# A change to a kernel

A Trainium2 kernel in raw Bass. Each change is traced through the code before it is run; then its result is given, and at the end why.

## The inputs

From the reference program:

~~~python
kernel_name = 'mk_conv_attn_hybrid_d4_conv_nchw1024_r4_e5d30c'
~~~

The reference program's inputs, by name, type and shape:

~~~text
x: float32 [8, 256, 16, 16]
L0_conv_theta_w: float32 [128, 256]
L0_conv_theta_b: float32 [128]
L0_conv_phi_w: float32 [128, 256]
L0_conv_phi_b: float32 [128]
L0_conv_g_w: float32 [128, 256]
L0_conv_g_b: float32 [128]
L0_conv_wz_w: float32 [256, 128]
L0_conv_wz_b: float32 [256]
L0_conv_bn_gamma: float32 [256]
L0_conv_bn_beta: float32 [256]
L1_conv_w1: float32 [64, 256, 1, 1]
L1_conv_peg_w: float32 [64, 1, 3, 3]
L1_conv_peg_b: float32 [64]
L1_conv_w2: float32 [64, 64, 3, 3]
L1_conv_w3: float32 [256, 64, 1, 1]
L1_conv_bn1_g: float32 [64]
L1_conv_bn1_b: float32 [64]
L1_conv_bn1_m: float32 [64]
L1_conv_bn1_v: float32 [64]
L1_conv_bn2_g: float32 [64]
L1_conv_bn2_b: float32 [64]
L1_conv_bn2_m: float32 [64]
L1_conv_bn2_v: float32 [64]
L1_conv_bn3_g: float32 [256]
L1_conv_bn3_b: float32 [256]
L1_conv_bn3_m: float32 [256]
L1_conv_bn3_v: float32 [256]
L2_attn_w_in: float32 [256, 768]
L2_attn_b_in: float32 [768]
L2_attn_w_out: float32 [256, 256]
L2_attn_b_out: float32 [256]
L2_ffn_weight: float32 [256, 256]
L3_attn_w_q: float32 [256, 256]
L3_attn_w_k: float32 [256, 256]
L3_attn_w_v: float32 [256, 256]
L3_attn_w_o: float32 [256, 256]
L3_ffn_We: float32 [8, 256, 256]
L3_ffn_be: float32 [8, 256]
L3_ffn_Wr: float32 [8, 256]
L3_ffn_br: float32 [8]
L3_ffn_Wo: float32 [256, 256]
L3_ffn_bo: float32 [256]
~~~

## The kernel

This version passes the check below. Parts that the changes do not touch are left out, as marked.

~~~python
from contextlib import ExitStack
import concourse.bass as bass
from concourse import mybir
F32 = mybir.dt.float32
BF16 = mybir.dt.bfloat16
I32 = mybir.dt.int32
ALU = mybir.AluOpType
ACT = mybir.ActivationFunctionType
AX = mybir.AxisListType
P = 128
BATCH, CH, IMG = 8, 256, 16
PIX = IMG * IMG
TOK = BATCH * PIX
NC2 = CH // P
INTER = 128
# ... lines 16 to 18 left out
PAD = IMG + 2
HEADS, DH = 16, 16
GROUPS = 4
EXPERTS = 8
SLOT = 32
# ... lines 24 to 31 left out
def columns(*fields):
    at, out = 0, {}
    for name, width in fields:
# ... lines 35 to 37 left out
FIX, FIX_N = columns(("ident", P), ("ones", P), ("stack", P), ("tie", 2 * EXPERTS),
                     ("low_half", 1), ("half_sign", 1), ("half_shift", 1), ("minus_half", 2))
FIXB, FIXB_N = columns(("ident", P), ("tri0", 4 * P), ("tri1", 2 * P))
# ... lines 41 to 46 left out
WT, WT_N = columns(("in0", NC2 * 3 * CH), ("out0", NC2 * CH), ("in1", NC2 * 3 * CH), ("out1", NC2 * CH),
                   ("tern", NC2 * CH), ("bv0", CH), ("bo0", CH), ("bq0", NC2), ("bk0", NC2))
WM, WM_N = columns(("We", NC2 * EXPERTS * CH), ("Wr", NC2 * EXPERTS), ("Wo", NC2 * CH), ("be", CH), ("bo", NC2),
                   ("br", 2 * EXPERTS))
UNITS = 3 * GROUPS
RING = 6
# ... lines 53 to 58 stand in the diff
K_PARTS = (0, 1, 0, 1, 2, 0)
STACK = DH * len(Q_PARTS)
MAX_ROWS = PARTS_OF_MAX * HEADS // GROUPS
MAX_AT, BIAS_AT = STACK, STACK + MAX_ROWS
# ... lines 63 to 68 stand in the diff
    out += [("O1", g, 3 * g + LAG + 4) for g in range(GROUPS)]
    out += [("OX", g, 3 * g + LAG + 6) for g in range(GROUPS)]
# ... lines 71 to 102 stand in the diff
    kind, n = piece[0], piece[3]
    out = []
    if kind in JOBS:
        out += [(f"bank_full{bank}", 1), (f"bank_drained{bank}", 1)]
    if kind == "O1":
        out += [(f"bank_full{6 + n % 2}", 1), (f"bank_drained{6 + n % 2}", 1)]
# ... lines 109 to 116 stand in the diff
class Counts:
    def __init__(self):
        self.bank, self.after, self.total = {}, {}, {}
        jobs = 0
        for p in in_order("tensor"):
# ... lines 122 to 127 left out
    def add(self, piece, signalled):
# ... lines 129 to 131 left out
COUNTS = Counts()
def build(nc, x_in, fix_in, fixb_in, bias_in, w0_in, w1_in, wt_in, wm_in, parts_dram, out):
    ctx = ExitStack()
    with ctx:
        def sb(name, shape, dt=F32, c=ctx):
            return c.enter_context(nc.sbuf_tensor(name, shape, dt))
        def sem(name):
            return ctx.enter_context(nc.semaphore(name))
# ... lines 140 to 144 left out
        X = sb("X", [P, 2 * BATCH, CH])
        def F(name, lo=0, n=None):
            at, w = FIX[name]
            return fix[:, at + lo:at + lo + (w - lo if n is None else n)]
        def FB(name, lo=0, n=None):
            at, w = FIXB[name]
            return fixb[:, at + lo:at + lo + (w - lo if n is None else n)]
        def T(name, lo=0, n=None):
            at, w = WT[name]
            return wt[:, at + lo:at + lo + (w - lo if n is None else n)]
        def M(name, lo=0, n=None):
            at, w = WM[name]
            return wm[:, at + lo:at + lo + (w - lo if n is None else n)]
        fix_loaded = sem("fix_loaded")
        fixb_loaded = sem("fixb_loaded")
        w0_loaded = sem("w0_loaded")
        w1_loaded = sem("w1_loaded")
        x_loaded = [sem(f"x_loaded{q}") for q in range(4)]
        wt_loaded = sem("wt_loaded")
# ... lines 164 to 169 stand in the diff
            w0 = eb("w0", [P, W0_N])
            w1 = eb("w1", [P, W1_N])
            xc = eb("xc", [P, NC2, TOK])
            z = eb("z", [P, NC2, TOK])
            x1 = eb("x1", [P, NC2, TOK])
# ... lines 175 to 181 left out
            at = eb("at", [P, 4, PIX])
# ... lines 183 to 278 left out
            def _(sp):
                sp.dma_start(w0[:], w0_in).then_inc(w0_loaded, 16)
# ... lines 281 to 286 left out
                sp.dma_start(fix[:], fix_in).then_inc(fix_loaded, 16)
                sp.dma_start(w1[:], w1_in).then_inc(w1_loaded, 16)
                sp.dma_start(fixb[:], fixb_in.bitcast(BF16)).then_inc(fixb_loaded, 16)
                sp.dma_start(wt[:], wt_in).then_inc(wt_loaded, 16)
                sp.dma_start(wm[:], wm_in).then_inc(wm_loaded, 16)
            @block.gpsimd
            def _(pool):
                pool.memset(hp1[:], 0.0).then_inc(padded_zero, 1)
                pool.memset(hp2[:], 0.0).then_inc(padded_zero, 1)
                pool.wait_ge(fix_loaded, 16)
                pool.wait_ge(bn_ve, 3)
# ... lines 298 to 303 stand in the diff
                        .then_inc(z_pow, 1)
                def add_x(o, n):
                    q = QUARTERS[n]
                    pool.wait_ge(z_scaled, 4 * o + n + 1)
                    x_ = x1[:, o, q * QUART:(q + 1) * QUART]
                    pool.tensor_tensor(x_, x_, xc[:, o, q * QUART:(q + 1) * QUART], ALU.add).then_inc(x1_by_pool, 1)
# ... lines 310 to 410 left out
            def _(act):
                act.wait_ge(w0_loaded, 16)
                for q in range(4):
                    act.wait_ge(theta_done, q + 1)
                    act.activation(th[:, q * QUART:(q + 1) * QUART], ps[:, q, :], ACT.Identity,
                                   bias=A0("theta_b")).then_inc(theta_out, 1)
                act.wait_ge(phi_done, 1)
                act.activation(ph[:, :], ps[:, 4, :], ACT.Identity, bias=A0("phi_b")).then_inc(phi_out, 1)
# ... lines 419 to 421 left out
                act.activation(sc[:].rearrange("p n b m -> p (n b m)"), sc[:].rearrange("p n b m -> p (n b m)"), ACT.Exp,
                               scale=float(INTER) ** -0.5).then_inc(exped, 1)
                act.wait_ge(turned, 2)
                act.activation(at[:, 2:4, :].rearrange("p a n -> p (a n)"), ps[:, 1, :], ACT.Copy).then_inc(turned_out_act, 1)
                yb = ys[:, :].rearrange("p (h k r n) -> p h r k n", h=2, k=2, r=2)
                for hb in range(2):
                    act.wait_ge(y_done, hb + 1)
                    for par in range(2):
                        act.activation(yb[:, hb, par], ps[:, 2 + 2 * par + hb, :].rearrange("p (k n) -> p k n", k=2),
                                       ACT.Copy).then_inc(y_out, 1)
                def z_to_sbuf(o, q):
                    act.wait_ge(z_done, 4 * o + q + 1)
                    act.activation(z[:, o, q * QUART:(q + 1) * QUART], ps[:, (6 + 4 * o + q) % 8, :], ACT.Identity,
                                   bias=A0("wz_b", o, 1)).then_inc(z_out, 1)
                def scale_z(o, n):
                    sl = slice(QUARTERS[n] * QUART, (QUARTERS[n] + 1) * QUART)
                    act.wait_ge(z_affine, o + 1)
                    act.activation(x1[:, o, sl], z[:, o, sl], ACT.Identity, scale=z_a[:, o:o + 1],
                                   bias=z_b[:, o:o + 1]).then_inc(z_scaled, 1)
# ... lines 441 to 457 left out
                for k in range(1, 4):
# ... lines 459 to 464 left out
                    if k < 3:
                        for q in range(4):
                            sl = slice(q * QUART, (q + 1) * QUART)
                            act.wait_ge(conv_done, 4 * k + q + 1)
                            act.activation(h[:, sl], ps[:, 4 * (2 - k) + q, :], ACT.Relu, bias=bnb[k - 1],
                                           scale=aff_a[k - 1]).then_inc(relu_out, 1)
# ... lines 471 to 480 left out
            def _(dve):
# ... lines 482 to 527 left out
                dve.tensor_tensor(sc3, sc3, sc_inv[:].unsqueeze(2).broadcast_to(wide), ALU.mult).then_inc(weights_ready, 1)
                for tap in range(9):
                    op = dve.tensor_scalar(dwq[:, tap, :], F("stack"), pegq[:, tap:tap + 1], None, ALU.mult)
                op.then_inc(wq_ready, 1)
                dve.wait_ge(turned, 1)
                dve.tensor_copy(at[:, 0:2, :].rearrange("p a n -> p (a n)"), ps[:, 0, :]).then_inc(turned_out_dve, 1)
                for k, v_ in enumerate(("v1", "v2", "v3")):
                    dve.tensor_scalar(inv_ve[k], A1(v_), EPS, None, ALU.add).then_inc(bn_ve, 1)
# ... lines 536 to 547 left out
                dve.wait_ge(wt_loaded, 16)
# ... lines 549 to 563 left out
                def variance(o):
                    settle(dve.bn_aggr(zmv[:, o, :], zst[:, o].rearrange("p a n -> p (a n)")))
                    dve.tensor_scalar(z_ve[:, o:o + 1], zmv[:, o, 1:2], EPS, None, ALU.add).then_inc(z_var, 1)
                def affine_z(o):
# ... lines 568 to 571 left out
                    dve.tensor_tensor(z_b[:, c], A0("beta", o, 1), z_t[:, c], ALU.subtract).then_inc(z_affine, 1)
# ... lines 573 to 600 left out
                def scale_of(k, n, acc_scale=None):
# ... lines 602 to 611 left out
                    dve.tensor_tensor(facn[k], fac[k], F("low_half"), ALU.mult).then_inc(scale_ready, 1)
# ... lines 613 to 618 left out
                dve.tensor_reduce(gmax[0], maxes[0], AX.X, ALU.max).then_inc(max_ready, 1)
# ... lines 620 to 622 left out
                for q in range(4):
# ... lines 624 to 627 left out
                    dve.scalar_tensor_tensor(lo3[:, :, sl], r1[:, :, sl], ROUND_1, hi3[:, :, sl],
                                             ALU.subtract, ALU.subtract).then_inc(parts_ready, 1)
                dve.wait_ge(padded_zero, 2)
                for k in range(1, 4):
# ... lines 632 to 642 left out
                    dve.tensor_reduce(gmax[k], maxes[k], AX.X, ALU.max).then_inc(max_ready, 1)
                    scale_of(k, 1, scl[0] if k == 1 else None)
                    affine_of(k)
                    for q in range(4):
# ... lines 647 to 651 left out
                        if k == 3:
                            dve.tensor_tensor(hq3[:, sl], n1[:, sl], n256[:, sl], ALU.add).then_inc(parts_ready, 1)
                        else:
                            dst = (hp1 if k == 1 else hp2)[:, 2 * q:2 * q + 2, 1:1 + IMG, 1:1 + IMG]
                            shape = "p (b h w) -> p b h w"
                            dve.tensor_tensor(dst, n1[:, sl].rearrange(shape, b=2, h=IMG),
                                              n256[:, sl].rearrange(shape, b=2, h=IMG), ALU.add).then_inc(parts_ready, 1)
                for q in range(4):
                    sl = slice(q * QUART, (q + 1) * QUART)
                    for o in range(NC2):
                        n = 2 * q + o
                        dve.wait_ge(conv_done, 12 + n + 1)
                        dve.scalar_tensor_tensor(pre[:, o, sl], ps[:, (4 + n) % 8, :], aff_a[2][:, o:o + 1], x1[:, o, sl],
                                                 ALU.mult, ALU.add).then_inc(res_added, 1)
# ... lines 666 to 669 left out
        with ExitStack() as c2:
            def lb(name, shape, dt=F32):
                return sb(name, shape, dt, c2)
            xn = lb("xn", [P, 2, 2, CH])
            xnT = lb("xnT", [P, 2, NC2, PIX])
            xnT3 = lb("xnT3", [P, 2, NC2, PIX])
            xt = lb("xt", [P, 2, 2, CH])
            spare = lb("spare", [P, 1])
            stats = lb("stats", [P, 2, 2, 6])
            mv = lb("mv", [P, 2, 2, 2])
# ... lines 680 to 691 stand in the diff
            OT = lb("OT", [P, 2, PIX])
            oinv = lb("oinv", [P, 2, 2, 4])
            attn = lb("attn", [P, 2, CH])
            attnT = lb("attnT", [P, NC2, PIX])
            lg = lb("lg", [P, 6, 2, EXPERTS])
            l1 = lb("l1", [P, 3, 2])
            gate = lb("gate", [P, 2, EXPERTS])
            gateT = lb("gateT", [EXPERTS, 2, P])
            acc = lb("acc", [P, 2, CH])
            accT = lb("accT", [P, NC2, PIX])
            res = lb("res", [P, 2, NC2, PIX])
# ... lines 703 to 716 stand in the diff
            def drained(eng, piece, less=0):
                wait(eng, f"bank_drained{bank_number(piece)}", piece, less)
            def bank(piece):
                return ps[:, COUNTS.bank[piece], :]
            def drain(piece):
                return sems[f"bank_drained{COUNTS.bank[piece]}"]
            def flat(ap):
                return ap.rearrange("p a n -> p (a n)")
            def which(stage):
                return stage % 2
            def normT(stage, batch):
                return xnT3[:, batch % 2] if stage == 3 else xnT[:, which(stage)]
# ... lines 729 to 737 stand in the diff
                return slice(0, BIAS_AT + (BIAS_ROWS if stage == 0 else 0))
            def sync_piece(sp, piece):
# ... lines 740 to 759 stand in the diff
                    wait(sp, "out_stored", before(piece))
                    drained(sp, piece)
                    sp.dma_start(out[OUT_LEAD + batch:OUT_LEAD + batch + 1, :, :].rearrange("b (c p) n -> p (b c) n", p=P),
                                 res[:, batch % 2]).then_inc(sems["out_stored"], 16)
            def pool_piece(pool, piece):
                kind, stage, batch, n = piece
                if kind == "LNa":
                    wait(pool, "var_ready", piece)
                    pool.tensor_tensor(rstd[:, which(stage)], ve[:, which(stage)], F("minus_half"), ALU.pow)\
                        .then_inc(sems["rstd_ready"], 1)
                if kind == "XB":
                    wait(pool, "xn_ready", ("LNb", stage, batch, 0))
# ... lines 772 to 798 stand in the diff
                mm = None
                def turn4(src):
                    for c in range(NC2):
                        for t in range(2):
                            mm = pe.transpose(d[:, c * PIX + t * P:c * PIX + (t + 1) * P],
# ... lines 804 to 812 left out
                def toks(w, wstep, w_at, src, width=CH):
                    for t in range(2):
                        for c in range(NC2):
                            mm = pe.matmul(d[:, t * width:(t + 1) * width], src[:, c, t * P:(t + 1) * P],
                                           w[:, c * wstep + w_at:c * wstep + w_at + width],
                                           start=(c == 0), stop=(c == 1))
                    return mm
                if kind == "T":
                    wait(pe, "xn_ready", ("LNb", stage, batch, 0))
# ... lines 822 to 827 stand in the diff
                    else:
# ... lines 829 to 834 stand in the diff
                    r = rows_of(0) if stage == 0 else slice(0, STACK)
# ... lines 836 to 842 stand in the diff
                                  FB("tri1").rearrange("p (j n) -> p j n", j=2), start=True, stop=False,
# ... lines 844 to 853 stand in the diff
                                       start=True, stop=True)
                if kind == "X":
                    g, part = n // 3, n % 3
# ... lines 857 to 862 stand in the diff
                    pe.matmul(d.rearrange("p (j n) -> p j n", n=width)[:, :, 0:P], FB("tri0", 0, P),
# ... lines 864 to 871 stand in the diff
                    drained(pe, ("X", stage, batch, 3 * n))
                    drained(pe, ("X", stage, batch, 3 * n + 1))
                    if n == 0:
# ... lines 875 to 888 stand in the diff
                if kind == "OX":
                    drained(pe, ("O1", stage, batch, n))
                    for t in range(2):
                        mm = pe.transpose(d[:, t * P:(t + 1) * P], OT[:, n % 2, t * P:(t + 1) * P], F("ident"))
                if kind == "AT":
                    drained(pe, ("OX", stage, batch, GROUPS - 1))
                    mm = turn4(attn)
                if kind == "PR":
                    drained(pe, ("AT", stage, batch, 0))
# ... lines 898 to 903 stand in the diff
                        mm = toks(M("Wr"), EXPERTS, 0, normT(stage, batch), EXPERTS)
                if kind == "GT":
                    wait(pe, "gates_ready", ("RT", stage, batch, 3))
                    for t in range(2):
                        mm = pe.transpose(d[0:EXPERTS, t * P:(t + 1) * P], gate[:, t, :], F("ident"))
                if kind == "GB":
                    drained(pe, ("GT", stage, batch, 0))
# ... lines 911 to 918 left out
                if kind == "CT":
                    drained(pe, ("E", stage, batch, 7))
                    drained(pe, ("E", stage, batch, 3))
                    mm = turn4(acc)
                if kind == "FO":
                    drained(pe, ("CT", stage, batch, 0))
# ... lines 925 to 931 left out
                if kind in JOBS:
                    mm.then_inc(sems[f"bank_full{COUNTS.bank[piece]}"], 1)
            def scalar_piece(act, piece):
                kind, stage, batch, n = piece
                par = batch % 2
                def copy_out(dst):
                    act.activation(dst, bank(piece), ACT.Copy).then_inc(drain(piece), 1)
                if kind == "T":
                    full(act, piece)
                    full(act, {3: ("E", 3, batch - 2, 7), 1: ("FF", 1, batch - 1, 0)}.get(stage, ("V", stage, batch - 1, 0)))
                    copy_out(flat(normT(stage, batch)))
# ... lines 943 to 963 stand in the diff
                    full(act, piece)
                    pt_free(act, piece)
                    act.activation(PT[:, n % PT_RING, :], bank(piece), ACT.Exp).then_inc(drain(piece), 1)
                if kind == "O1":
                    full(act, piece)
                    full(act, earlier_unit("OX", stage, batch, n, 2, GROUPS))
                    act.activation(OT[:, n % 2, :], ps[:, 6 + n % 2, 0:PIX], ACT.Copy)\
                        .then_inc(sems[f"bank_drained{6 + n % 2}"], 1)
# ... lines 972 to 975 left out
                if kind == "RT" and n == 0:
                    wait(act, "router_shifted", ("R", stage, batch, 0))
                    act.activation(lg[:, 5], lg[:, 1], ACT.Exp).then_inc(sems["router_exp"], 1)
                if kind == "GT":
                    full(act, piece)
                    act.activation(flat(gateT), bank(piece)[0:EXPERTS, 0:2 * P], ACT.Copy).then_inc(drain(piece), 1)
# ... lines 982 to 989 left out
                if kind == "FO":
                    full(act, piece)
                    wait(act, "out_stored", before(piece, 2))
                    for o in range(NC2):
                        op = act.activation(res[:, par, o, :], bank(piece)[:, o * PIX:(o + 1) * PIX], ACT.Identity,
# ... lines 995 to 1002 stand in the diff
                local = [0]
                def settle(ins):
                    local[0] += 1
                    ins.then_inc(sems["dve_step"], 1)
                    wait(dve, "dve_step", piece, settled(piece) - local[0])
# ... lines 1008 to 1011 left out
                if kind == "LNa":
                    if stage % 2:
                        drained(dve, ("PR", stage - 1, batch, 0))
# ... lines 1015 to 1022 left out
                    dve.tensor_tensor(ve[:, m], ve[:, m], mv[:, m, :, 1], ALU.add).then_inc(sems["var_ready"], 1)
                if kind == "LNb":
                    wait(dve, "rstd_ready", ("LNa", stage, batch, 0))
                    full(dve, ("T", stage, batch - 1, 0))
                    for t in range(2):
# ... lines 1028 to 1040 stand in the diff
                        else:
                            op = dve.tensor_copy(dst, src)
                    op.then_inc(drain(piece), 1)
                if kind == "S":
                    full(dve, piece)
                    g, part = n // 3, n % 3
                    w_ = P if part == 0 else PIX
                    group = nmax[:, par, g]
# ... lines 1049 to 1055 stand in the diff
                    first, second = (nparts[:, n % 2, :, r] for r in range(PARTS_OF_MAX))
                    settle(dve.tensor_copy(first, nmax[:, par, n]))
                    dve.tensor_tensor(second, nmax[:, par, n], first, ALU.subtract).then_inc(sems["max_split"], 1)
                if kind == "OX":
                    full(dve, piece)
# ... lines 1061 to 1064 left out
                    dve.tensor_tensor(attn[:, :, 4 * DH * n:4 * DH * (n + 1)].rearrange("p t (j d) -> p t j d", j=4),
                                      o4[:, :, :, 0:DH], oinv[:, n % 2].unsqueeze(3).broadcast_to([P, 2, 4, DH]),
                                      ALU.mult).then_inc(drain(piece), 1)
                if kind in ("PR", "FF"):
                    full(dve, piece)
                    if kind == "PR" and stage == 0:
                        wait(dve, "x_biased", ("XB", 0, batch, 0))
# ... lines 1072 to 1074 left out
                    dve.tensor_tensor(flat(xt[:, par]) if stage == 2 else old, bank(piece), old, ALU.add)\
                       .then_inc(drain(piece), 1)
                L, D, C, one, two, E = (lg[:, k] for k in range(6))
# ... lines 1078 to 1085 left out
                if kind == "R":
                    full(dve, piece)
                    dve.tensor_tensor(L, bank(piece)[:, 0:2 * EXPERTS].rearrange("p (t e) -> p t e", t=2),
                                      M("br").rearrange("p (t e) -> p t e", t=2), ALU.add).then_inc(drain(piece), 1)
                    drained(dve, piece)
                    settle(dve.tensor_reduce(l1[:, 0, :], L, AX.X, ALU.max))
                    dve.tensor_tensor(D, L, wide(l1[:, 0, :]), ALU.subtract).then_inc(sems["router_shifted"], 1)
                if kind == "RT" and n == 0:
                    wait(dve, "router_shifted", ("R", stage, batch, 0))
# ... lines 1095 to 1101 left out
                if kind == "RT" and n == 3:
                    wait(dve, "router_exp", ("RT", stage, batch, 0))
# ... lines 1104 to 1107 left out
                    dve.tensor_tensor(gate[:], one, wide(m), ALU.mult).then_inc(sems["gates_ready"], 1)
                if kind == "E":
                    t, e = n // 4, n % 4
                    if e == 0:
                        drained(dve, ("GB", stage, batch, 0))
                    else:
                        drained(dve, ("E", stage, batch, n - 1))
                    full(dve, piece)
                    for k in range(2):
                        op = dve.scalar_tensor_tensor(acc[:, t, :], bank(piece)[:, k * CH:(k + 1) * CH],
                                                      gate[:, t, 2 * e + k:2 * e + k + 1], acc[:, t, :], ALU.mult, ALU.add)
                        if k == 0:
                            settle(op)
                    op.then_inc(drain(piece), 1)
                assert local[0] == settled(piece), piece
# ... lines 1123 to 1170 stand in the diff
def bf16_bits(np, v):
    u = np.ascontiguousarray(v, np.float32).view(np.uint32)
    return ((u + 0x7FFF + (u >> 16 & 1)) >> 16).astype(np.uint16)
def _fixed(np):
    fix = np.zeros((P, FIX_N), np.float32)
# ... lines 1176 to 1196 left out
    def parts(v):
# ... lines 1198 to 1203 left out
    first = 2.0 ** -(2.0 ** -(np.log2(HEADS) - 3))
# ... lines 1205 to 1207 left out
    bias = np.zeros((BIAS_ROWS, 2, HEADS, PIX), np.float32)
# ... lines 1209 to 1211 left out
def kernel(**inputs):
# ... lines 1213 to 1224 left out
    def pack(layout, total, **parts):
        buf = np.zeros((P, total), f32)
        for name, a in parts.items():
            at, n = layout[name]
# ... lines 1229 to 1256 left out
    fix, fixb, bias = _fixed(np)
# ... lines 1258 to 1267 left out
~~~

## The check

Each version is built for the chip and then run in the instruction-level simulator with its race detector on. The run must end, and the outputs must be finite and agree with the reference within bounds. A version can fail by a data race, a semaphore race, a deadlock, NaN or inf, wrong values, a read of memory that it has not written, or a refusal by the build. The simulator fills memory that was never written with NaN and refuses most reads of bytes that still belong to an earlier tile.

## Change 1, to the kernel above

~~~diff
--- before.py
+++ after.py
@@ -53,6 +53,7 @@
 OUT_LEAD = 0
 BODY = 12
 PT_RING = 6
+STACKS = 3
 LAG = 6
 PARTS_OF_MAX = 2
 Q_PARTS = (0, 0, 1, 1, 0, 2)
@@ -63,6 +64,7 @@
 BIAS_ROWS = 6
 def attention():
     out = [("S", u, u) for u in range(UNITS)]
+    out += [("MS", g, 3 * g + 2) for g in range(GROUPS)]
     out += [("M", g, 3 * g + 4) for g in range(GROUPS)]
     out += [("X", u, u + LAG) for u in range(UNITS)]
     out += [("O0", g, 3 * g + LAG + 3) for g in range(GROUPS)]
@@ -71,32 +73,33 @@
     return out
 LONG = ("V", "PR", "FF", "E")
 FLOW = {
-    0: (("LNa", 0, 0, -17), ("LNb", 0, 0, -15), ("XB", 0, 0, -13), ("T", 0, 0, -14), ("Q", 0, 0, -12),
-        ("SPLIT", 0, 0, -11), ("K", 0, 0, -10), ("SPLIT", 0, 1, -9), ("LOAD", 0, 0, -6), ("LOAD", 0, 1, -6),
-        ("V", 0, 0, -5), ("AT", 0, 0, 22), ("PR", 0, 0, 24), ("LNa", 1, 0, 26), ("LNb", 1, 0, 27),
-        ("T", 1, 0, 28), ("FF", 1, 0, 30)),
-    2: (("LNa", 2, 0, -17), ("LNb", 2, 0, -15), ("T", 2, 0, -14), ("Q", 2, 0, -12), ("SPLIT", 2, 0, -11),
-        ("K", 2, 0, -10), ("SPLIT", 2, 1, -9), ("LOAD", 2, 0, -6), ("LOAD", 2, 1, -6), ("V", 2, 0, -5),
-        ("AT", 2, 0, 22), ("PR", 2, 0, 23),
+    0: (("LNa", 0, 0, -21), ("LNb", 0, 0, -19), ("XB", 0, 0, -17), ("T", 0, 0, -18), ("Q", 0, 0, -16),
+        ("SPLIT", 0, 0, -15), ("K", 0, 0, -15), ("SPLIT", 0, 1, -14), ("LOAD", 0, 0, -11), ("LOAD", 0, 1, -10),
+        ("V", 0, 0, -10), ("PAD", 0, 0, -9), ("AT", 0, 0, 22), ("PR", 0, 0, 23), ("LNa", 1, 0, 24), ("LNb", 1, 0, 25),
+        ("T", 1, 0, 27), ("FF", 1, 0, 29)),
+    2: (("LNa", 2, 0, -21), ("LNb", 2, 0, -19), ("T", 2, 0, -18), ("Q", 2, 0, -16),
+        ("SPLIT", 2, 0, -15), ("K", 2, 0, -15), ("SPLIT", 2, 1, -14), ("LOAD", 2, 0, -11), ("LOAD", 2, 1, -10),
+        ("V", 2, 0, -10), ("AT", 2, 0, 22), ("PR", 2, 0, 23),
         ("LNa", 3, 0, 24), ("LNb", 3, 0, 25), ("T", 3, 0, 26), ("R", 3, 0, 27), ("RT", 3, 0, 27),
-        ("RT", 3, 1, 28), ("RT", 3, 2, 29), ("RT", 3, 3, 30), ("GT", 3, 0, 31), ("E", 3, 0, 31),
-        ("GB", 3, 0, 32), ("E", 3, 1, 32), ("E", 3, 2, 33), ("E", 3, 3, 34), ("E", 3, 4, 35), ("E", 3, 5, 36),
-        ("E", 3, 6, 37), ("E", 3, 7, 38), ("CT", 3, 0, 40), ("FO", 3, 0, 41)),
+        ("RT", 3, 1, 28), ("RT", 3, 2, 29), ("RT", 3, 3, 30), ("GT", 3, 0, 31),
+        ("GB", 3, 0, 32), ("E", 3, 0, 33), ("E", 3, 1, 34), ("E", 3, 2, 35), ("E", 3, 3, 36), ("E", 3, 4, 37),
+        ("E", 3, 5, 39), ("E", 3, 6, 40), ("E", 3, 7, 41), ("CT", 3, 0, 43), ("FO", 3, 0, 45)),
 }
-BEGINS = {0: [BODY * b for b in range(BATCH)], 2: [BODY * (BATCH + b) for b in range(BATCH)]}
+BODIES = [(0, b) for b in range(BATCH)] + [(2, b) for b in range(BATCH)]
+def body(stage, batch):
+    return BODIES.index((stage - stage % 2, batch))
 def in_order(engines):
     out = []
-    for s in (0, 2):
-        for b, begin in enumerate(BEGINS[s]):
-            for k, (kind, n, step) in enumerate(attention()):
-                group = 0 if engines == "tensor" or kind in ("S", "M") else 2
-                out.append(((begin + step, group, s, 0, -b, k), (kind, s, b, n)))
-            for k, (kind, stage, n, step) in enumerate(FLOW[s]):
-                place = (step, 1) if engines == "tensor" else (step + 1, 1) if kind in LONG else (step, 2)
-                out.append(((begin + place[0], place[1], s, 1, -b, k), (kind, stage, b, n)))
+    for at, (s, b) in enumerate(BODIES):
+        for k, (kind, n, step) in enumerate(attention()):
+            group = 0 if engines == "tensor" or kind in ("S", "MS", "M") else 2
+            out.append(((BODY * at + step, group, 0, -at, k), (kind, s, b, n)))
+        for k, (kind, stage, n, step) in enumerate(FLOW[s]):
+            place = (step, 1) if engines == "tensor" else (step + 1, 1) if kind in LONG else (step, 2)
+            out.append(((BODY * at + place[0], place[1], 1, -at, k), (kind, stage, b, n)))
     return [piece for _, piece in sorted(out)]
 JOBS = ("S", "M", "X", "OX", "T", "Q", "K", "V", "AT", "PR", "FF", "R", "GT", "GB", "E", "CT", "FO")
-SETTLED = {"LNa": 2, "M": 1, "OX": 1, "R": 1, "RT": 3, "E": 1}
+SETTLED = {"LNa": 2, "MS": 1, "OX": 1, "R": 1, "RT": 3, "E": 1}
 def settled(piece):
     return SETTLED.get(piece[0], 0) + (piece[0] == "RT" and piece[3] == 3)
 def signals(piece, bank):
@@ -109,8 +112,9 @@
     if kind in SETTLED:
         out.append(("dve_step", settled(piece)))
     out += {"LNa": [("var_ready", 1), ("rstd_ready", 1)], "LNb": [("xn_ready", 1)], "XB": [("x_biased", 1)],
-            "M": [("max_split", 1)], "FO": [("out_stored", 16)],
-            "SPLIT": [("rest_ready", 1), ("second_ready", 1), ("third_ready", 1), (f"parts_stored{n}", 16)],
+            "MS": [("max_split", 1)], "PAD": [("padded", 3)] if n < STACKS else [], "FO": [("out_stored", 16)],
+            "Q": [("first_ready0", 1)], "K": [("first_ready1", 1)],
+            "SPLIT": [(f"second_ready{n}", 1), (f"third_ready{n}", 1), (f"parts_stored{n}", 16)],
             "LOAD": [(f"stack_loaded{n}", 16 * (len(Q_PARTS) + (piece[1] == 0 and n == 0)))],
             "R": [("router_shifted", 1)], "RT": {0: [("router_exp", 1)], 3: [("gates_ready", 1)]}.get(n, [])}.get(kind, [])
     return out
@@ -164,6 +168,7 @@
         wm_loaded = sem("wm_loaded")
         dve_done = sem("dve_done")
         tern_summed = sem("tern_summed")
+        wq_halved = sem("wq_halved")
         with ExitStack() as c1:
             def eb(name, shape, dt=F32):
                 return sb(name, shape, dt, c1)
@@ -298,6 +303,10 @@
                 for k in range(3):
                     pool.tensor_tensor(inv_rs[k], inv_ve[k], F("minus_half", 0, 2 if k == 2 else 1),
                                        ALU.pow).then_inc(bn_pow, 1)
+                pool.wait_ge(wt_loaded, 16)
+                for w in ("in0", "in1"):
+                    q_ = T(w).rearrange("p (c n) -> p c n", c=NC2)[:, :, 0:CH]
+                    pool.tensor_scalar(q_, q_, DH ** -0.5, None, ALU.mult).then_inc(wq_halved, 1)
                 def z_deviation(o):
                     pool.wait_ge(z_var, o + 1)
                     pool.tensor_tensor(z_rstd[:, o:o + 1], z_ve[:, o:o + 1], F("minus_half", 0, 1), ALU.pow)\
@@ -680,12 +689,11 @@
             ve = lb("ve", [P, 2, 2])
             rstd = lb("rstd", [P, 2, 2])
             bq_scaled = lb("bq_scaled", [P, NC2])
-            qk = lb("qk", [P, 2, NC2, PIX])
             rest = lb("rest", [P, 2, NC2, PIX])
             parts = lb("parts", [P, 2, 3, NC2, PIX], BF16)
-            QS = lb("QS", [P, 2, HEADS, PIX], BF16)
-            KS = lb("KS", [P, 2, HEADS, PIX], BF16)
-            V = lb("V", [P, 2, 2, HEADS, SLOT])
+            QS = lb("QS", [P, STACKS, HEADS, PIX], BF16)
+            KS = lb("KS", [P, STACKS, HEADS, PIX], BF16)
+            V = lb("V", [P, STACKS, 2, HEADS, SLOT])
             nmax = lb("nmax", [P, 2, GROUPS, 2, 4])
             nparts = lb("nparts", [P, 2, 2, PARTS_OF_MAX, 4], BF16)
             PT = lb("PT", [P, PT_RING, 512])
@@ -703,14 +711,15 @@
             sems = {name: sem(name) for name in COUNTS.total}
             prepared = sem("prepared")
             bias_loaded = sem("bias_loaded")
-            chosen_ready = sem("chosen_ready")
             asked = {}
             def wait(eng, name, piece, less=0):
-                value = COUNTS.after.get((piece, name))
+                value = COUNTS.after.get((piece, name)) if piece else None
                 if value is not None and value - less > asked.get((id(eng), name), 0):
                     asked[id(eng), name] = value - less
                     eng.wait_ge(sems[name], value - less)
             def bank_number(piece):
+                if piece is None:
+                    return None
                 return 6 + piece[3] % 2 if piece[0] == "O1" else COUNTS.bank.get(piece)
             def full(eng, piece):
                 wait(eng, f"bank_full{bank_number(piece)}", piece)
@@ -729,9 +738,13 @@
             def before(piece, by=1):
                 return piece[0], piece[1], piece[2] - by, piece[3]
             def previous(kind, stage, batch, n, by=1):
-                if stage >= 2 and batch < by:
-                    return kind, stage - 2, batch - by + BATCH, n
-                return kind, stage, batch - by, n
+                at = body(stage, batch) - by
+                if at < 0:
+                    return None
+                s, b = BODIES[at]
+                return kind, s + stage % 2, b, n
+            def stack(stage, batch):
+                return body(stage, batch) % STACKS
             def earlier_unit(kind, stage, batch, n, by, per):
                 return previous(kind, stage, batch, (n - by) % per, (by - n + per - 1) // per)
             def rows_of(stage):
@@ -740,20 +753,20 @@
                 kind, stage, batch, n = piece
                 if kind == "SPLIT":
                     wait(sp, f"stack_loaded{n}", previous("LOAD", stage, batch, n))
-                    wait(sp, "third_ready", piece)
+                    wait(sp, f"third_ready{n}", piece)
                     sp.dma_start(parts_dram[n].rearrange("r (c p) n -> p (r c) n", p=P),
                                  parts[:, n].rearrange("p r c n -> p (r c) n"))\
                         .then_inc(sems[f"parts_stored{n}"], 16)
                 if kind == "LOAD":
-                    full(sp, ("X", *previous("X", stage, batch, UNITS - 1, 2)[1:]))
+                    full(sp, previous("X", stage, batch, UNITS - 1, STACKS))
                     wait(sp, f"parts_stored{n}", ("SPLIT", stage, batch, n))
                     for c, r in enumerate((Q_PARTS, K_PARTS)[n]):
-                        sp.dma_start((QS, KS)[n][DH * c:DH * (c + 1), batch % 2],
+                        sp.dma_start((QS, KS)[n][DH * c:DH * (c + 1), stack(stage, batch)],
                                      parts_dram[n, r].rearrange("(h d) n -> d h n", d=DH))\
                             .then_inc(sems[f"stack_loaded{n}"], 16)
                     if stage == 0 and n == 0:
                         zeros = fixb_in[P - 1:P, FIXB["tri0"][0]:FIXB["tri0"][0] + 4 * P].bitcast(BF16)
-                        sp.dma_start(QS[MAX_AT:MAX_AT + MAX_ROWS, batch % 2].rearrange("p (a h) n -> p a (h n)", h=2),
+                        sp.dma_start(QS[MAX_AT:MAX_AT + MAX_ROWS, stack(stage, batch)].rearrange("p (a h) n -> p a (h n)", h=2),
                                      zeros.unsqueeze(1).broadcast_to([MAX_ROWS, HEADS // 2, 4 * P]))\
                             .then_inc(sems[f"stack_loaded{n}"], 16)
                 if kind == "FO":
@@ -772,27 +785,41 @@
                     x_ = X[:, 2 * batch:2 * batch + 2, :]
                     pool.tensor_tensor(x_, x_, T("bo0").unsqueeze(1).broadcast_to([P, 2, CH]), ALU.add)\
                         .then_inc(sems["x_biased"], 1)
+                if kind == "PAD" and batch < STACKS:
+                    pads = V[:, stack(stage, batch)].rearrange("p t h s -> p (t h) s")
+                    done = COUNTS.after[piece, "padded"]
+                    pool.memset(pads[:, :, DH + 1:], 0.0).then_inc(sems["padded"], 1)
+                    pool.memset(pads[:, :, DH:DH + 1], 1.0).then_inc(sems["padded"], 1)
+                    pool.wait_ge(sems["padded"], done - 1)
+                    if batch == 0:
+                        pool.wait_ge(fixb_loaded, 16)
+                    chosen = FB("ident")[MAX_AT:MAX_AT + MAX_ROWS, MAX_AT:MAX_AT + MAX_ROWS]
+                    half = MAX_ROWS // PARTS_OF_MAX
+                    one_per_row = [chosen[:, r * half:(r + 1) * half].unsqueeze(1).unsqueeze(3)
+                                   .broadcast_to([MAX_ROWS, GROUPS, half, PIX]) for r in range(PARTS_OF_MAX)]
+                    pool.tensor_tensor(KS[MAX_AT:MAX_AT + MAX_ROWS, stack(stage, batch)]
+                                       .rearrange("p (g h) n -> p g h n", h=half), *one_per_row, ALU.add)\
+                        .then_inc(sems["padded"], 1)
+                    pool.wait_ge(sems["padded"], done)
                 if kind == "SPLIT" and (stage, batch) != (0, 0):
-                    split(pool, piece, False)
-            def split(eng, piece, copies):
+                    split(pool, piece)
+            def split(eng, piece):
                 kind, stage, batch, n = piece
                 drained(eng, ("QK"[n], stage, batch, 0))
-                first, second, third = (parts[:, n, r] for r in range(3))
+                second, third = (parts[:, n, r] for r in (1, 2))
                 by_row = "p c (m n) -> p (c m) n"
-                eng.tensor_tensor(rest[:, n], qk[:, n], first, ALU.subtract).then_inc(sems["rest_ready"], 1)
-                wait(eng, "rest_ready", piece)
                 wait(eng, f"parts_stored{n}", previous(*piece))
-                if copies:
-                    eng.tensor_copy(second, rest[:, n]).then_inc(sems["second_ready"], 1)
+                if (stage, batch) == (0, 0):
+                    eng.tensor_copy(second, rest[:, n]).then_inc(sems[f"second_ready{n}"], 1)
                 else:
                     eng.tensor_tensor(second.rearrange(by_row, n=P), rest[:, n].rearrange(by_row, n=P),
                                       F("ones").unsqueeze(1).broadcast_to([P, NC2 * 2, P]), ALU.mult)\
-                       .then_inc(sems["second_ready"], 1)
-                wait(eng, "second_ready", piece)
-                eng.tensor_tensor(third, rest[:, n], second, ALU.subtract).then_inc(sems["third_ready"], 1)
+                       .then_inc(sems[f"second_ready{n}"], 1)
+                wait(eng, f"second_ready{n}", piece)
+                eng.tensor_tensor(third, rest[:, n], second, ALU.subtract).then_inc(sems[f"third_ready{n}"], 1)
             def tensor_piece(pe, piece):
                 kind, stage, batch, n = piece
-                par = batch % 2
+                par, at = batch % 2, stack(stage, batch)
                 if kind in JOBS:
                     drained(pe, piece, 1)
                     d = bank(piece)
@@ -822,6 +849,8 @@
                     mm = turn4(xn[:, which(stage)])
                 if kind in ("Q", "K", "V"):
                     drained(pe, ("T", stage, batch, 0))
+                    if piece == ("Q", *BODIES[0], 0):
+                        pe.wait_ge(wq_halved, 2)
                     w = T("in0" if stage == 0 else "in1")
                     if kind == "V":
                         mm = toks(w, 3 * CH, 2 * CH, normT(stage, batch))
@@ -829,6 +858,9 @@
                         mm = rows(w, 0 if kind == "Q" else CH, normT(stage, batch))
                 if kind == "S":
                     if n == 0:
+                        if piece == ("S", *BODIES[0], 0):
+                            pe.wait_ge(fixb_loaded, 16)
+                            pe.wait_ge(bias_loaded, 32 * STACKS)
                         for k in range(2):
                             wait(pe, f"stack_loaded{k}", ("LOAD", stage, batch, k))
                     g, part = n // 3, n % 3
@@ -836,7 +868,7 @@
                     if part == 0:
                         pe.matmul(d, FB("ident"), FB("tri0"), start=True, stop=False, skip_group_check=True)
                         for j in range(4):
-                            mm = pe.matmul(d[:, j * P:(j + 1) * P], QS[r, par, 4 * g + j, 0:P], KS[r, par, 4 * g + j, 0:P],
+                            mm = pe.matmul(d[:, j * P:(j + 1) * P], QS[r, at, 4 * g + j, 0:P], KS[r, at, 4 * g + j, 0:P],
                                            start=False, stop=(j == 3), skip_group_check=True)
                     else:
                         pe.matmul(d.rearrange("p (j k n) -> p j k n", j=2, k=2)[:, :, 1, :], FB("ident"),
@@ -844,10 +876,10 @@
                                   skip_group_check=True)
                         for jj in range(2):
                             h = 4 * g + 2 * (part - 1) + jj
-                            mm = pe.matmul(d[:, jj * PIX:(jj + 1) * PIX], QS[r, par, h, P:2 * P], KS[r, par, h, :],
+                            mm = pe.matmul(d[:, jj * PIX:(jj + 1) * PIX], QS[r, at, h, P:2 * P], KS[r, at, h, :],
                                            start=False, stop=(jj == 1), skip_group_check=True)
                 if kind == "M":
-                    wait(pe, "max_split", piece)
+                    wait(pe, "max_split", ("MS", *piece[1:]))
                     for t in range(2):
                         mm = pe.matmul(d[MAX_AT:MAX_AT + MAX_ROWS, t * P:(t + 1) * P],
                                        nparts[:, n % 2, t].rearrange("p r h -> p (r h)"), FB("ident"),
@@ -857,6 +889,8 @@
                     r = rows_of(stage)
                     if part == 0:
                         drained(pe, ("M", stage, batch, g))
+                    if n == 0:
+                        wait(pe, "padded", ("PAD", stage, batch, 0))
                     heads = (0, 1) if part == 0 else (2, 3) if part == 1 else (0, 1, 2, 3)
                     kt = part // 2
                     width = 512 // len(heads)
@@ -864,8 +898,8 @@
                               FB("ident").unsqueeze(1).broadcast_to([P, len(heads), P]), start=True, stop=False,
                               skip_group_check=True)
                     for k, j in enumerate(heads):
-                        mm = pe.matmul(d[:, k * width:(k + 1) * width], KS[r, par, 4 * g + j, kt * P:(kt + 1) * P],
-                                       QS[r, par, 4 * g + j, kt * P:], start=False, stop=(k == len(heads) - 1),
+                        mm = pe.matmul(d[:, k * width:(k + 1) * width], KS[r, at, 4 * g + j, kt * P:(kt + 1) * P],
+                                       QS[r, at, 4 * g + j, kt * P:], start=False, stop=(k == len(heads) - 1),
                                        skip_group_check=True)
                 if kind == "O0":
                     o = ps[:, 6 + n % 2, :]
@@ -875,14 +909,14 @@
                         drained(pe, ("V", stage, batch, 0))
                     drained(pe, ("O1", stage, batch, n), 1)
                     for j in range(4):
-                        pe.matmul(o[32 * j:32 * j + 32, 0:PIX], V[:, par, 0, 4 * n + j, :],
+                        pe.matmul(o[32 * j:32 * j + 32, 0:PIX], V[:, at, 0, 4 * n + j, :],
                                   PT[:, (3 * n + j // 2) % PT_RING, (j % 2) * PIX:(j % 2 + 1) * PIX],
                                   start=True, stop=False, skip_group_check=True)
                 if kind == "O1":
                     o = ps[:, 6 + n % 2, :]
                     drained(pe, ("X", stage, batch, 3 * n + 2))
                     for j in range(4):
-                        mm = pe.matmul(o[32 * j:32 * j + 32, P:PIX], V[:, par, 1, 4 * n + j, :],
+                        mm = pe.matmul(o[32 * j:32 * j + 32, P:PIX], V[:, at, 1, 4 * n + j, :],
                                        PT[:, (3 * n + 2) % PT_RING, j * P:(j + 1) * P],
                                        start=False, stop=True, skip_group_check=True)
                     mm.then_inc(sems[f"bank_full{6 + n % 2}"], 1)
@@ -898,6 +932,8 @@
                     mm = toks(T("out0" if stage == 0 else "out1"), CH, 0, attnT)
                 if kind in ("FF", "R"):
                     drained(pe, ("T", stage, batch, 0))
+                    if piece == ("R", 3, 0, 0):
+                        pe.wait_ge(wm_loaded, 16)
                     if kind == "FF":
                         mm = toks(T("tern"), CH, 0, normT(stage, batch))
                     else:
@@ -943,21 +979,18 @@
                 if kind in ("Q", "K"):
                     k = "QK".index(kind)
                     full(act, piece)
-                    wait(act, "rest_ready", previous("SPLIT", stage, batch, k))
                     wait(act, f"parts_stored{k}", previous("SPLIT", stage, batch, k))
-                    scale = DH ** -0.5 if kind == "Q" else 1.0
-                    for dst in (qk[:, k], parts[:, k, 0]):
-                        if stage == 0:
-                            bias = bq_scaled if kind == "Q" else T("bk0")
-                            for c in range(NC2):
-                                op = act.activation(dst[:, c, :], bank(piece)[:, c * PIX:(c + 1) * PIX], ACT.Identity,
-                                                    scale=scale, bias=bias[:, c:c + 1])
-                        else:
-                            op = act.activation(flat(dst), bank(piece), ACT.Copy, scale=scale)
-                    op.then_inc(drain(piece), 1)
+                    if stage == 0:
+                        bias = bq_scaled if kind == "Q" else T("bk0")
+                        for c in range(NC2):
+                            op = act.activation(parts[:, k, 0, c, :], bank(piece)[:, c * PIX:(c + 1) * PIX], ACT.Identity,
+                                                bias=bias[:, c:c + 1])
+                    else:
+                        op = act.activation(flat(parts[:, k, 0]), bank(piece), ACT.Copy)
+                    op.then_inc(sems[f"first_ready{k}"], 1)
                 if kind == "M":
                     full(act, piece)
-                    act.activation(QS[MAX_AT:MAX_AT + MAX_ROWS, par, 4 * n:4 * n + 4, :],
+                    act.activation(QS[MAX_AT:MAX_AT + MAX_ROWS, stack(stage, batch), 4 * n:4 * n + 4, :],
                                    bank(piece)[MAX_AT:MAX_AT + MAX_ROWS, 0:PIX].unsqueeze(1)
                                    .broadcast_to([MAX_ROWS, 4, PIX]), ACT.Copy).then_inc(drain(piece), 1)
                 if kind == "X":
@@ -995,8 +1028,9 @@
                                             bias=M("bo", o, 1))
                     op.then_inc(drain(piece), 1)
             def pt_free(eng, piece):
-                kind, stage, batch, n = earlier_unit("X", piece[1], piece[2], piece[3], PT_RING, UNITS)
-                full(eng, ("O1", stage, batch, n // 3))
+                earlier = earlier_unit("X", *piece[1:], PT_RING, UNITS)
+                if earlier:
+                    full(eng, ("O1", *earlier[1:3], earlier[3] // 3))
             def vector_piece(dve, piece):
                 kind, stage, batch, n = piece
                 par = batch % 2
@@ -1028,13 +1062,25 @@
                         op = dve.tensor_scalar(xn[:, m, t, :], src[:, t, :], mv[:, m, t, 0:1], rstd[:, m, t:t + 1],
                                                ALU.subtract, ALU.mult)
                     op.then_inc(sems["xn_ready"], 1)
+                if kind in ("Q", "K"):
+                    k = "QK".index(kind)
+                    wait(dve, f"first_ready{k}", piece)
+                    wait(dve, f"third_ready{k}", previous("SPLIT", stage, batch, k))
+                    if stage == 0:
+                        bias = bq_scaled if kind == "Q" else T("bk0")
+                        for c in range(NC2):
+                            op = dve.scalar_tensor_tensor(rest[:, k, c, :], bank(piece)[:, c * PIX:(c + 1) * PIX],
+                                                          bias[:, c:c + 1], parts[:, k, 0, c, :], ALU.add, ALU.subtract)
+                    else:
+                        op = dve.tensor_tensor(flat(rest[:, k]), bank(piece), flat(parts[:, k, 0]), ALU.subtract)
+                    op.then_inc(drain(piece), 1)
                 if kind == "SPLIT" and (stage, batch) == (0, 0):
-                    split(dve, piece, True)
+                    split(dve, piece)
                 if kind == "V":
                     full(dve, piece)
-                    full(dve, ("O1", stage, batch - 2, GROUPS - 1))
+                    full(dve, previous("O1", stage, batch, GROUPS - 1, STACKS))
                     for t in range(2):
-                        dst = V[:, par, t, :, 0:DH]
+                        dst = V[:, stack(stage, batch), t, :, 0:DH]
                         src = bank(piece)[:, t * CH:(t + 1) * CH].rearrange("p (h d) -> p h d", d=DH)
                         if stage == 0:
                             op = dve.tensor_tensor(dst, src, T("bv0").rearrange("p (h d) -> p h d", d=DH), ALU.add)
@@ -1049,7 +1095,7 @@
                     dve.tensor_reduce(group[:, 0, :] if part == 0 else group[:, 1, 2 * part - 2:2 * part],
                                       bank(piece).rearrange("p (j n) -> p j n", n=w_),
                                       AX.X, ALU.max, negate=True).then_inc(drain(piece), 1)
-                if kind == "M":
+                if kind == "MS":
                     for part in range(3):
                         drained(dve, ("S", stage, batch, 3 * n + part))
                     full(dve, earlier_unit("M", stage, batch, n, 2, GROUPS))
@@ -1123,48 +1169,29 @@
             with nc.Block() as block:
                 @block.sync
                 def _(sp):
-                    for k, stack in enumerate((QS, KS)):
-                        for par in range(2):
-                            sp.dma_start(stack[BIAS_AT:BIAS_AT + BIAS_ROWS, par], bias_in[:, k].bitcast(BF16))\
+                    for k, stacks in enumerate((QS, KS)):
+                        for par in range(STACKS):
+                            sp.dma_start(stacks[BIAS_AT:BIAS_AT + BIAS_ROWS, par], bias_in[:, k].bitcast(BF16))\
                               .then_inc(bias_loaded, 16)
                     for piece in in_order("others"):
                         sync_piece(sp, piece)
                     sp.wait_ge(sems["out_stored"], COUNTS.total["out_stored"])
                 @block.gpsimd
                 def _(pool):
-                    pool.memset(V[:, :, :, :, DH:].rearrange("p a t h s -> p (a t h) s"), 0.0).then_inc(prepared, 1)
-                    pool.wait_ge(prepared, 1)
-                    pool.memset(V[:].rearrange("p a t h s -> p (a t h) s")[:, :, DH:DH + 1], 1.0).then_inc(prepared, 1)
-                    pool.wait_ge(fixb_loaded, 16)
-                    chosen = FB("ident")[MAX_AT:MAX_AT + MAX_ROWS, MAX_AT:MAX_AT + MAX_ROWS]
-                    half = MAX_ROWS // PARTS_OF_MAX
-                    pool.wait_ge(prepared, 2)
-                    for par in range(2):
-                        one_per_row = [chosen[:, r * half:(r + 1) * half].unsqueeze(1).unsqueeze(3)
-                                       .broadcast_to([MAX_ROWS, GROUPS, half, PIX]) for r in range(PARTS_OF_MAX)]
-                        pool.tensor_tensor(KS[MAX_AT:MAX_AT + MAX_ROWS, par].rearrange("p (g h) n -> p g h n", h=half),
-                                           *one_per_row, ALU.add).then_inc(chosen_ready, 1)
-                        pool.wait_ge(chosen_ready, par + 1)
                     for piece in in_order("others"):
                         pool_piece(pool, piece)
                 @block.tensor
                 def _(pe):
-                    pe.wait_ge(fixb_loaded, 16)
-                    pe.wait_ge(wm_loaded, 16)
-                    pe.wait_ge(bias_loaded, 64)
-                    pe.wait_ge(prepared, 2)
-                    pe.wait_ge(chosen_ready, 2)
                     for piece in in_order("tensor"):
                         tensor_piece(pe, piece)
                 @block.scalar
                 def _(act):
-                    act.wait_ge(prepared, 3)
+                    act.wait_ge(prepared, 1)
                     for piece in in_order("others"):
                         scalar_piece(act, piece)
                 @block.vector
                 def _(dve):
                     dve.wait_ge(wt_loaded, 16)
-                    dve.wait_ge(prepared, 2)
                     dve.tensor_scalar(bq_scaled[:], T("bq0"), DH ** -0.5, None, ALU.mult).then_inc(prepared, 1)
                     for piece in in_order("others"):
                         vector_piece(dve, piece)
~~~

### Trace

1. The hunks, in order.
 - `STACKS = 3` is added; `attention()` gains "MS" at step 3g+2.
 - `FLOW` moves the preparation earlier and adds ("PAD", 0, 0, -9). `BODIES`, `body` and `in_order` are rebuilt, and `SETTLED` moves its entry from M to MS.
 - `signals`: `max_split` moves to MS. New are `padded`, `first_ready0/1`, and per-n `second_ready` and `third_ready`; `rest_ready` goes.
 - `wq_halved`: the pool engine scales the q columns of in0 and in1 in place.
 - Buffers: `qk` is removed; QS, KS and V get three slots. `chosen_ready` is removed.
 - `previous` and `stack` are rewritten; LOAD writes slot `stack(stage, batch)`.
 - Pool gets the PAD piece; `split` loses its subtraction and the rest is made on the vector engine.
 - Tensor: new waits at Q, S, X and R; S, X, O0 and O1 index by `at`. Scalar: one copy per Q/K and the M slot. Vector: Q/K rest, V slot, MS.
 - Block starts: six bias DMAs; the pool preparation and five tensor waits are removed; scalar waits `prepared` 1.

2. Space. QS and KS grow from 16384 to 24576 bytes each, V from 8192 to 12288, and `qk` frees 4096: net +16384 per partition. The large second-phase tensors sum to about 176 KB against roughly 208 KiB (212992 bytes) usable on trn2. Space closes.

3. Query scaling. Pool multiplies `T("in0")` and `T("in1")` after `wt_loaded` 16 and signals twice; PE waits `wq_halved` 2 at Q of body 0, its first use of the q columns. The bias is scaled separately in `bq_scaled`, so scale*(Wx)+scale*b is preserved. Closed on the printed lines.

4. Q/K rest. ACT reads the bank and writes `parts[:, k, 0]`, then increments `first_ready{k}`. DVE waits that count, subtracts into `rest` and drains the bank. Could ACT overwrite parts while the previous split reads them? It waits `parts_stored{k}` of the previous SPLIT, which follows `third_ready`. Could DVE overwrite `rest`? It waits the previous `third_ready{k}`. `split` waits the drain before it reads `rest`. Only one PSUM operand appears in each DVE instruction. These hold.

5. Slot reuse. LOAD of body 3 (slot 0) waits X unit 11 of body 0; V of body 3 waits O1 group 3 of body 0. `previous` returns None for a negative index, and `wait` accepts None. Bias DMAs number 2*3, giving 96, equal to 32*STACKS. These close.

6. Removed start-of-block waits. Formerly PE waited `fixb_loaded`, `wm_loaded`, `bias_loaded`, `prepared` 2 and `chosen_ready` 2 before any piece. `fixb_loaded` and `bias_loaded` now stand at the first S, `wm_loaded` at the first R. `chosen_ready` covered KS rows MAX_AT on; its replacement is `padded`, waited only at `if kind == "X": ... if n == 0: wait(pe, "padded", ("PAD", stage, batch, 0))`. Is X the first reader of those rows?

7. STACK = 16*6 = 96, MAX_ROWS = 2*16/4 = 8, so MAX_AT = 96 and BIAS_AT = 104. S of stage 0 takes `r = rows_of(0)`, that is slice(0, 110), and reads `KS[r, at, 4 * g + j, 0:P]`. Rows 96 to 103 lie inside. They are written by PAD: `pool.tensor_tensor(KS[MAX_AT:MAX_AT + MAX_ROWS, stack(stage, batch)]...`. S unit 0 stands at step 0 and X unit 0 at step 6, so S is the first reader.

8. Does another chain order PAD of body 0 before S of body 0? At S, PE waits `fixb_loaded`, `bias_loaded`, `stack_loaded0` and `stack_loaded1`. The LOADs run on SP after `parts_stored{n}`, after `third_ready{n}`, which DVE signals in body 0 since `(stage, batch) == (0, 0)` sends the split there. No pool instruction is in that chain. The zeros DMA writes QS, not KS.

9. Could PE have picked up the order through body 1? PE jobs before S are T0, Q0, K0, V0, T1 (-6), Q1 (-4) and K1 (-3). T1 needs `xn_ready` of body 1, hence `rstd_ready` of LNa in body 1, at 12-21 = -9. PAD of body 0 is also at -9 in the same group, and the sort key -at puts body 1 first: pool runs LNa1, then PAD0. The `rstd_ready` increment therefore precedes PAD0. XB1 (-5) and SPLIT1 (-3, -2) follow PAD0, but x_biased is waited only at PR, and SPLIT1 feeds LOAD of body 1 at steps 1 and 2. With seven earlier jobs on six banks, S unit 0 reuses the bank of Q0, drained by DVE. No pool completion after PAD0 reaches PE before S0.

10. So the KS write of 8 rows by 4096 elements on pool and the first score matmuls have no order. Zero QS rows do not excuse the read, because the matmul still reads the KS bytes, and the Trainium skill says engines run in parallel and synchronise only through semaphores.

11. The count of `padded`. `signals` has `kind, n = piece[0], piece[3]` and `"PAD": [("padded", 3)] if n < STACKS else []`. PAD always has n = 0, so all eight batches count 3: 3, 6, 9, 12 up to 24. Pool executes PAD only for `batch < STACKS`, so the semaphore stops at 9. X unit 0 of body 3 asks for `padded` at 12, above the earlier 9. The summing lines of `Counts` are left out, but passing code uses `after` as a running total. PE would stop there for good: a second fault, met three bodies later.

12. MS then M. MS waits the three S drains of its group and signals `max_split`; M waits the count of `("MS", *piece[1:])`, and MS waits the M two groups back before rewriting `nparts`. ACT writes the QS max rows of group n only after M is full, hence after S of that group. Closed.

13. Weighing. Two faults stand: an unordered KS write and read between PAD and S in body 0, independent of schedule since no wait joins them, and an unreachable `padded` wait in body 3. The first is reached in the first scores, long before PE gets to body 3. A detector that reports races as accesses happen should name the race; one that reports only at the end would leave the hang to show. The forecast is a data race on KS rows 96 to 103, with the hang as the runner-up.

Verdict before the run: it fails with a data race (chance of passing: 2 in 100).

### Result

The version failed with a data race.

~~~text
RaceCondition: Single-core race (core 0)
READ(KS) without proper synchronization with prior op WRITE(KS) which is Pool instruction #24, but this READ is only synchronized with Pool instructions through #21.
Prior Instruction I-1202 :  PL TensorTensor wait:S[fixb_loaded]>=16 out=[dt.bfloat16@KS_set+1179648:[[12288, 8], [1, 4096]]] in=[dt.bfloat16@fixb_set+86112:[[896, 8], [0, 4], [1, 4], [0, 256]], dt.bfloat16@fixb_set+86116:[[896, 8], [0, 4], [1, 4], [0, 256]]] op=AluOpType.add  update:S[padded]++1
Current Instruction I-1479 :  PE Matmult out=[dt.float32@ps_set+512:[[4096, 128], [1, 128]]] in=[dt.bfloat16@KS_set:[[12288, 110], [1, 128]], dt.bfloat16@QS_set:[[12288, 110], [1, 128]]] start_tensor_calc=False stop_tensor_calc=False tile_size=(128, 128) tile_position=(0, 0) 
~~~

## Trying a fix

Steps 7 to 10 found it: the message's Pool #24, I-1202, is PAD's 8-row write at KS row 96, and PE I-1479 is a score matmul over 110 rows, synchronised only through Pool #21. The `padded` wait belongs at S. Step 11's unreachable count is mended too.

~~~diff
--- before.py
+++ after.py
@@ -113,5 +113,5 @@
         out.append(("dve_step", settled(piece)))
     out += {"LNa": [("var_ready", 1), ("rstd_ready", 1)], "LNb": [("xn_ready", 1)], "XB": [("x_biased", 1)],
-            "MS": [("max_split", 1)], "PAD": [("padded", 3)] if n < STACKS else [], "FO": [("out_stored", 16)],
+            "MS": [("max_split", 1)], "PAD": [("padded", 3)] if piece[2] < STACKS else [], "FO": [("out_stored", 16)],
             "Q": [("first_ready0", 1)], "K": [("first_ready1", 1)],
             "SPLIT": [(f"second_ready{n}", 1), (f"third_ready{n}", 1), (f"parts_stored{n}", 16)],
@@ -864,4 +864,5 @@
                         for k in range(2):
                             wait(pe, f"stack_loaded{k}", ("LOAD", stage, batch, k))
+                        wait(pe, "padded", ("PAD", stage, batch, 0))
                     g, part = n // 3, n % 3
                     r = rows_of(0) if stage == 0 else slice(0, STACK)
@@ -890,6 +891,4 @@
                     if part == 0:
                         drained(pe, ("M", stage, batch, g))
-                    if n == 0:
-                        wait(pe, "padded", ("PAD", stage, batch, 0))
                     heads = (0, 1) if part == 0 else (2, 3) if part == 1 else (0, 1, 2, 3)
                     kt = part // 2
~~~

S now waits for 3, 6 and 9 in the first three bodies, before any read of the KS rows, and the same waits cover the later X and V reads. PAD stands at step -9 and needs nothing from its own scores, so the earlier wait closes no cycle. Bodies from the fourth on count and ask for nothing new. Each next `padded` increment follows pool's wait for the previous total. The remaining risk is a fault in left-out lines or the moved schedule. Chance of passing: 86 in 100.

The patched version passed the check.

The run confirms that the two edits together pass the check; the patched version was not run on a chip. It does not prove the count edit alone, since no run reached the fourth body without it. The patch cures the fault: the `padded` wait now precedes the first read of the KS rows. It gives up only PE's freedom to start a body's scores before its PAD has ended. One sentence of the try is too wide: within one PAD the second `memset` increments `padded` with no wait after the first. That is harmless, since both increments are counted by the `done - 1` wait that follows. The wait for the previous total stands before the first increment of the next PAD. No other place needs mending in the printed lines.

## Why change 1 failed

The deciding rule, from the Trainium skill's architecture page, is that engines are ordered only through semaphores. Before the change `pe.wait_ge(chosen_ready, 2)` at PE's start protected these reads. A chip has the same hazard: QS rows 96 to 103 are zero here, so finite stale KS bytes would add nothing, but a stale NaN or inf pattern would spoil the scores.

The trace in hindsight. Steps 7 and 9 decided it: rows 96 to 103 lie in the S operand, and PE's last tie to Pool is LNa of body 1, before PAD. The message's `ps_set+512` also agrees with step 9's bank of Q0.

Step 8 is false in "No pool instruction is in that chain". The split waits for Q's drain, Q for T, T for `xn_ready`, and that for Pool's `rstd_ready`, and Q also for `wq_halved`. The true fact is that no Pool instruction from PAD on is in it.

Step 11's second fault recounts: 3 × 3 = 9 signalled, 12 asked in body 3. The race masked it, so no run showed it; the patched version lacks it through `piece[2] < STACKS`. Steps 9 and 11 rested partly on the left-out `Counts` lines, step 2 on a total not fully printed.

To carry over. When waits at the start of a block are replaced by waits inside pieces, find the first reader of every row written, helper rows inside a wider operand slice included, and see that a wait at or before it, or a chain of waits through other engines, orders the write before that read. Where a piece runs only for some batches, check that the counted increments use the same index as the code that issues them.
